# A change to a kernel

A Trainium2 kernel in raw Bass. Each change is traced through the code before it is run; then its result is given, and at the end why.

## The kernel

This version passes the check below.

~~~python
from contextlib import ExitStack
import concourse.bass as bass
from concourse import mybir
F32 = mybir.dt.float32
F32R = mybir.dt.float32r
ALU = mybir.AluOpType
ACT = mybir.ActivationFunctionType
AX_X = mybir.AxisListType.X
P = 128
D = 256
DK = D // P
S = 256
IT = S // P
H = 16
DH = 64
DA = H * DH
PAIRS = H // 2
HALF = PAIRS // 2
LEAD = 2
RING = 4
T_LAG, O_LAG, A_LAG = 2, 3, 4
X_STEP = PAIRS - LEAD - 1
STAGES = 4
EPS = 1e-5
SCALE = DH ** -0.5
DFF = 4 * D
FT = DFF // P
WCOLS = 2048
FILL, START, STEADY, LAST, DRAIN = ("nxt",), ("cur", "nxt"), ("prv", "cur", "nxt"), ("prv", "cur"), ("prv",)
LEFT, RIGHT = slice(0, DH), slice(DH, 2 * DH)
class Units:
    def __init__(self, x_units, batches):
        self.order = [unit for m in range(PAIRS) for units in units_of(m, x_units) for unit in units]
        self.batches = batches
        self.before_loop = self._size(FILL) + self._size(START)
        self.total = self.before_loop + (batches - 2) * len(self.order) + self._size(LAST) + self._size(DRAIN)
        assert len(self.order) % 2 == 0
    def _size(self, parts):
        return sum(part in parts for _, part in self.order)
    def _ahead(self, t, parts):
        if parts in (FILL, START):
            return self._size(FILL) if parts == START else 0
        if parts == DRAIN:
            return self.total - self._size(DRAIN)
        return self.before_loop
    def _place(self, unit, parts):
        return [u for u, part in self.order if part in parts].index(unit)
    def through(self, t, unit, parts):
        n = self._ahead(t, parts) + self._place(unit, parts) + 1
        return (t - 1) * len(self.order) + n if parts in (STEADY, LAST) else n
    def ahead(self, t, parts):
        n = self._ahead(t, parts)
        return (t - 1) * len(self.order) + n if parts in (STEADY, LAST) else n
    def through_qk(self, t, m, parts):
        if m >= LEAD:
            return self.through(t, ("qk", m), parts)
        before = [u for u, part in self.order if part in (FILL if parts == START else STEADY)]
        return self.ahead(t, parts) - (len(before) - before.index(("qk", m)) - 1)
    def bank(self, unit, parts):
        return (self._ahead(None, parts) + self._place(unit, parts)) % 2
def units_of(m, x_units):
    other = [(("v", 0, 1), "cur"), (("wo", 0, 0), "prv"), (("wo", 0, 1), "prv"), (("v", 1, 0), "cur"),
             (("v", 1, 1), "cur"), (("wo", 1, 0), "prv"), (("wo", 1, 1), "prv"), (("v", 0, 0), "nxt")][m]
    qk = (("qk", m + LEAD), "cur") if m < PAIRS - LEAD else (("qk", m + LEAD - PAIRS), "nxt")
    o = (("o", m - O_LAG), "cur") if m >= O_LAG else (("o", m - O_LAG + PAIRS), "prv")
    x = [(("x", i), "nxt") for i in range(x_units if m == X_STEP else 0)]
    return [other, qk] + x[:1], [o] + x[1:]
def pair_behind(t, m, lag, parts):
    if m >= lag:
        return (t, m - lag) if "cur" in parts else None
    return (t - 1, m - lag + PAIRS) if "prv" in parts else None
def batch_of(t, part):
    return t - 1 if part == "prv" else t if part == "cur" else t + 1
def at_least(eng, sem, value):
    if not (isinstance(value, int) and value <= 0):
        eng.wait_ge(sem, value)
def over_batches(eng, batches, iteration, unroll=1):
    iteration(-1, FILL, 1)
    iteration(0, START, 0)
    with eng.Fori(1, batches - unroll, unroll) as t:
        for i in range(unroll):
            iteration(t + i if i else t, STEADY, (1 + i) % 2)
    iteration(batches - 1, LAST, 1)
    iteration(batches, DRAIN, 0)
def block_kernel(nc, x, ctx, ln1_g, ln1_b, ln2_g, ln2_b, ln3_g, ln3_b, sa_wq, sa_wk, sa_wv, sa_wo, sa_bo,
                 ca_wq, ca_wk, ca_wv, ca_wo, ca_bo, ff_w1, ff_b1, ff_w2, ff_b2, out):
    B = x.shape[0]
    DC = ctx.shape[2]
    stack = ExitStack()
    with stack:
        def sb(name, shape, dt=F32):
            return stack.enter_context(nc.sbuf_tensor(name, shape, dt))
        def psum(name, shape):
            return stack.enter_context(nc.psum_tensor(name, shape, F32))
        def sem(name):
            return stack.enter_context(nc.semaphore(name))
        x_sa = nc.dram_tensor("x_sa_dram", (B, S, D), F32).ap()
        x_ca = nc.dram_tensor("x_ca_dram", (B, S, D), F32).ap()
        s_ps = psum("s_ps", [P, 2, 2, IT * S])
        pt_ps = psum("pt_ps", [P, 2, 2 * S])
        unit_ps = psum("unit_ps", [P, 2, 2 * S])
        w_hi = sb("w_hi", [P, 4, WCOLS], F32R)
        w_lo = sb("w_lo", [P, 4, WCOLS], F32R)
        w_stage = sb("w_stage", [P, STAGES, WCOLS])
        ln_gain = sb("ln_gain", [P, 3, D])
        ln_bias = sb("ln_bias", [P, 3, D])
        b1_col = sb("b1_col", [P, 2 * FT])
        out_bias = sb("out_bias", [P, 3, D])
        ident = sb("ident", [P, P])
        neg_half = sb("neg_half", [P, IT])
        eps = sb("eps", [P, IT])
        x_ln = sb("x_ln", [P, IT, D])
        x_n = sb("x_n", [P, IT, D])
        ctx_in = sb("ctx_in", [P, IT, DK * P])
        x_res = sb("x_res", [P, IT, D])
        x_rb = sb("x_rb", [P, IT, D])
        x_out = sb("x_out", [P, IT, D])
        bn = sb("bn", [P, IT, 6])
        mean_var = sb("mean_var", [P, IT, 2])
        var_eps = sb("var_eps", [P, IT])
        rstd = sb("rstd", [P, IT])
        hT_hi = sb("hT_hi", [P, 2, DK, S], F32R)
        hT_lo = sb("hT_lo", [P, 2, DK, S], F32R)
        qk_hi = sb("qk_hi", [P, RING, 2, S], F32R)
        qk_lo = sb("qk_lo", [P, RING, 2, S], F32R)
        v_hl = sb("v_hl", [P, IT, H, 2 * DH], F32R)
        probs = sb("probs", [P, 2, 2 * IT, S])
        neg_max = sb("neg_max", [P, 2, 2 * IT])
        row_sum = sb("row_sum", [P, 2, 2 * IT])
        row_inv = sb("row_inv", [P, 2, 2 * IT])
        pT_hi = sb("pT_hi", [P, 2, 2, 2 * S], F32R)
        pT_lo = sb("pT_lo", [P, 2, 2, 2 * S], F32R)
        o_lo = sb("o_lo", [DH, 2, 2 * S])
        o_sum = sb("o_sum", [P, 2, S])
        hid = o_sum
        a_hi = sb("a_hi", [P, PAIRS, S], F32R)
        a_lo = sb("a_lo", [P, PAIRS, S], F32R)
        gate = sb("gate", [P, 2, S])
        const_ready = sem("const_ready")
        ident_zero = sem("ident_zero")
        param_ld = sem("param_ld")
        stage_ld = [sem(f"stage_ld{i}") for i in range(STAGES)]
        w_hi_done = sem("w_hi_done")
        w_done = sem("w_done")
        class NormSemaphores:
            def __init__(self, name):
                self.x_ld = sem(f"{name}_x_ld")
                self.res_ld = sem(f"{name}_res_ld")
                self.stored = sem(f"{name}_stored")
                self.bn_done = sem(f"{name}_bn_done")
                self.stats_done = sem(f"{name}_stats_done")
                self.scaled = sem(f"{name}_scaled")
                self.eps_done = sem(f"{name}_eps_done")
                self.rstd_ready = sem(f"{name}_rstd_ready")
                self.ln_done = sem(f"{name}_ln_done")
                self.x_full = sem(f"{name}_x_full")
                self.x_hi = sem(f"{name}_x_hi")
                self.xrb_done = sem(f"{name}_xrb_done")
        class AttentionPass(NormSemaphores):
            def __init__(self, name, norm, x_in, x_to, has_ctx, weights, w0, before):
                super().__init__(name)
                self.norm, self.x_in, self.x_to, self.weights, self.w0, self.before = norm, x_in, x_to, weights, w0, before
                self.has_ctx = has_ctx
                self.kv = 1 if has_ctx else 0
                self.x_parts = [(0, range(DK)), (1, range(DK))] if has_ctx else [(0, range(k, k + 1)) for k in range(DK)]
                self.units = Units(len(self.x_parts), B)
                self.ctx_ld = sem(f"{name}_ctx_ld")
                self.qk_full = sem(f"{name}_qk_full")
                self.qk_hi = sem(f"{name}_qk_hi")
                self.v_full = sem(f"{name}_v_full")
                self.v_hi = sem(f"{name}_v_hi")
                self.s_full = sem(f"{name}_s_full")
                self.max_done = sem(f"{name}_max_done")
                self.exp_done = sem(f"{name}_exp_done")
                self.inv_done = sem(f"{name}_inv_done")
                self.norm_done = sem(f"{name}_norm_done")
                self.pt_full = sem(f"{name}_pt_full")
                self.pt_hi = sem(f"{name}_pt_hi")
                self.pt_lo = sem(f"{name}_pt_lo")
                self.o_full = sem(f"{name}_o_full")
                self.o_bot = sem(f"{name}_o_bot")
                self.a_hi_done = sem(f"{name}_a_hi_done")
                self.a_done = sem(f"{name}_a_done")
                self.wo_full = sem(f"{name}_wo_full")
                self.unit_done = sem(f"{name}_unit_done")
        class FeedForwardPass(NormSemaphores):
            def __init__(self, name, norm, x_in):
                super().__init__(name)
                self.norm, self.x_in, self.has_ctx = norm, x_in, False
                self.x_lo = sem(f"{name}_x_lo")
                self.p_full = sem(f"{name}_p_full")
                self.gate_done = sem(f"{name}_gate_done")
                self.hid_done = sem(f"{name}_hid_done")
                self.u_hi = sem(f"{name}_u_hi")
                self.u_lo = sem(f"{name}_u_lo")
                self.w2_full = sem(f"{name}_w2_full")
                self.y_done = sem(f"{name}_y_done")
        sa = AttentionPass("sa", 0, x, x_sa, False, [(sa_wq, SCALE), (sa_wk, 1.0), (sa_wv, 1.0), (sa_wo, 1.0)], 0, None)
        ca = AttentionPass("ca", 1, x_sa, x_ca, True, [(ca_wq, SCALE), (ca_wk, 1.0), (ca_wv, 1.0), (ca_wo, 1.0)], 4, sa)
        ff = FeedForwardPass("ff", 2, x_ca)
        passes = (sa, ca)
        after = {sa: ca, ca: ff}
        w1_v = ff_w1.rearrange("(k p) n -> p k n", p=P)
        staged = [(w, scale, slot) for ph in passes for slot, (w, scale) in enumerate(ph.weights)]
        staged += [(w1_v[:, 0, :], 1.0, 0), (w1_v[:, 1, :], 1.0, 1), (ff_w2, 1.0, 2)]
        assert DC - P == P // 2
        def w_pieces(n):
            w = staged[n][0]
            if w.shape[0] == P:
                return [(w, slice(0, P), slice(0, WCOLS))]
            if w.shape[0] == DC:
                return [(w[0:P, :], slice(0, P), slice(0, DA)), (w[P:, :], LEFT, slice(DA, 2 * DA)), (w[P:, :], RIGHT, slice(DA, 2 * DA))]
            return [(w.rearrange("(k p) n -> p k n", p=P), slice(0, P), slice(0, WCOLS))]
        def weights_after(ph):
            return range(ph.w0 + 4, min(ph.w0 + 8, len(staged)))
        def tiles(a):
            return a.rearrange("(i p) d -> p i d", p=P)
        def f32(a):
            return a.bitcast(F32)
        block = stack.enter_context(nc.Block())
        @block.sync
        def _(sp):
            def load_weight(n):
                if n >= STAGES:
                    sp.wait_ge(w_done, n - STAGES + 1)
                for w, rows, cols in w_pieces(n):
                    dst = w_stage[rows, n % STAGES, cols]
                    if len(w.shape) == 3:
                        dst = dst.rearrange("p (k n) -> p k n", k=w.shape[1])
                    sp.dma_start(dst, w).then_inc(stage_ld[n % STAGES], 16)
            def load_inputs(ph, b):
                at_least(sp, ph.ln_done, b)
                sp.dma_start(x_ln[:], tiles(ph.x_in[b])).then_inc(ph.x_ld, 16)
                if ph.has_ctx:
                    at_least(sp, ph.x_full, len(ph.x_parts) * b)
                    sp.dma_start(ctx_in[:, :, 0:DC], tiles(ctx[b])).then_inc(ph.ctx_ld, 16)
                    sp.dma_start(ctx_in[:, :, DC:], tiles(ctx[b])[:, :, P:]).then_inc(ph.ctx_ld, 16)
            def attention(ph):
                def iteration(t, parts, _parity):
                    if "nxt" in parts and not (ph.before and parts == FILL):
                        load_inputs(ph, t + 1)
                    if parts == FILL and not ph.before:
                        for n in range(4):
                            load_weight(n)
                    if parts == START:
                        for n in weights_after(ph):
                            load_weight(n)
                    if parts == DRAIN:
                        sp.wait_ge(ph.ln_done, B)
                        load_inputs(after[ph], 0)
                    if "prv" in parts:
                        sp.wait_ge(ph.unit_done, ph.units.through(t, ("wo", 1, 1), parts))
                        sp.dma_start(tiles(ph.x_to[t - 1]), x_out[:]).then_inc(ph.stored, 16)
                        sp.wait_ge(ph.stored, 16 * t)
                    if "cur" in parts:
                        at_least(sp, ph.xrb_done, t)
                        sp.dma_start(x_res[:], tiles(ph.x_in[t])).then_inc(ph.res_ld, 16)
                over_batches(sp, B, iteration)
            for i, (g, b) in enumerate(((ln1_g, ln1_b), (ln2_g, ln2_b), (ln3_g, ln3_b))):
                sp.dma_start(ln_gain[:, i, :], g.unsqueeze(0).broadcast_to([P, D])).then_inc(param_ld, 16)
                sp.dma_start(ln_bias[:, i, :], b.unsqueeze(0).broadcast_to([P, D])).then_inc(param_ld, 16)
            sp.dma_start(b1_col[:], ff_b1.rearrange("(k p) -> p k", p=P),
                             allow_slow_non_contiguous=True).then_inc(param_ld, 16)
            for i, b in enumerate((sa_bo, ca_bo, ff_b2)):
                sp.dma_start(out_bias[:, i, :], b.unsqueeze(0).broadcast_to([P, D])).then_inc(param_ld, 16)
            for ph in passes:
                attention(ph)
            def iteration(t, parts, _parity):
                if "nxt" in parts and parts != FILL:
                    load_inputs(ff, t + 1)
                if "prv" in parts:
                    sp.wait_ge(ff.y_done, IT * t)
                    sp.dma_start(tiles(out[t - 1]), x_out[:]).then_inc(ff.stored, 16)
                    sp.wait_ge(ff.stored, 16 * t)
                if "cur" in parts:
                    at_least(sp, ff.xrb_done, t)
                    sp.dma_start(x_res[:], tiles(x_ca[t])).then_inc(ff.res_ld, 16)
            over_batches(sp, B, iteration, unroll=2)
            sp.wait_ge(ff.stored, 16 * B)
        @block.tensor
        def _(pe):
            def three(a_hi, a_lo, b_hi, b_lo):
                return [(a_hi, b_hi), (a_hi, b_lo), (a_lo, b_hi)]
            def product(dst, terms, start=True, stop=True):
                for n, (a, b) in enumerate(terms):
                    last = nc.tensor.matmul(dst, a, b, start=start and n == 0, stop=stop and n == len(terms) - 1)
                return last
            def attention(ph):
                def scores(t, m, parts):
                    g = t * PAIRS + m
                    r = m % RING
                    pe.wait_ge(ph.unit_done, ph.units.through_qk(t, m, parts))
                    at_least(pe, ph.exp_done, g - 1)
                    for it in range(IT):
                        rows = slice(it * P, (it + 1) * P)
                        for n, (q, k) in enumerate(((qk_hi, qk_hi), (qk_hi, qk_lo), (qk_lo, qk_hi))):
                            for hd, part in enumerate((LEFT, RIGHT)):
                                last = nc.tensor.matmul(s_ps[:, m % 2, hd, it * S:(it + 1) * S], q[part, r, 0, rows],
                                                        k[part, r, 1, :], start=n == 0, stop=n == 2)
                    last.then_inc(ph.s_full, 1)
                def transpose_probs(t, m):
                    g = t * PAIRS + m
                    pe.wait_ge(ph.norm_done, g + 1)
                    at_least(pe, ph.pt_lo, g)
                    for hd in range(2):
                        for jt in range(IT):
                            for it in range(IT):
                                last = nc.tensor.transpose(pt_ps[:, hd, jt * S + it * P:jt * S + (it + 1) * P],
                                                           probs[:, m % 2, hd * IT + it, jt * P:(jt + 1) * P], ident[:])
                    last.then_inc(ph.pt_full, 1)
                def projection(slot, cols, side, tokens):
                    terms = []
                    for k in range(DK):
                        w = slice(k * DA + cols.start, k * DA + cols.stop)
                        if side == 1 and k == DK - 1:
                            terms += [(w_hi[:, slot, w], hT_hi[:, side, k, tokens]), (w_lo[LEFT, slot, w], hT_hi[LEFT, side, k, tokens])]
                        else:
                            terms += three(w_hi[:, slot, w], w_lo[:, slot, w], hT_hi[:, side, k, tokens], hT_lo[:, side, k, tokens])
                    return terms
                def run_unit(t, parts, unit, part):
                    b = batch_of(t, part)
                    if unit[0] in ("qk", "v") and part == "nxt":
                        pe.wait_ge(ph.unit_done, ph.units.through(t, ("x", len(ph.x_parts) - 1), parts))
                    bank = unit_ps[:, ph.units.bank(unit, parts), :]
                    at_least(pe, ph.unit_done, ph.units.through(t, unit, parts) - 2)
                    if unit[0] == "qk":
                        m = unit[1]
                        if parts == FILL and m == 0:
                            pe.wait_ge(w_done, ph.w0 + 2)
                        cols = slice(m * P, (m + 1) * P)
                        product(bank[:, 0:S], projection(0, cols, 0, slice(0, S)))
                        product(bank[:, S:2 * S], projection(1, cols, ph.kv, slice(0, S))).then_inc(ph.qk_full, 1)
                    elif unit[0] == "wo":
                        _, half, it = unit
                        pe.wait_ge(ph.a_done, b * PAIRS + (half + 1) * HALF)
                        rows = slice(it * P, (it + 1) * P)
                        product(bank[:, 0:D],
                                [term for m in range(half * HALF, (half + 1) * HALF)
                                 for term in three(a_hi[:, m, rows], a_lo[:, m, rows], w_hi[:, 3, m * D:(m + 1) * D],
                                                   w_lo[:, 3, m * D:(m + 1) * D])]).then_inc(ph.wo_full, 1)
                    elif unit[0] == "o":
                        m = unit[1]
                        pe.wait_ge(ph.pt_lo, b * PAIRS + m + 1)
                        for hd in range(2):
                            for n, (jt, pT) in enumerate((jt, pT) for jt in range(IT) for pT in (pT_hi, pT_lo)):
                                last = nc.tensor.matmul(bank[:, hd * S:(hd + 1) * S], v_hl[:, jt, 2 * m + hd, :],
                                                        pT[:, m % 2, hd, jt * S:(jt + 1) * S], start=n == 0, stop=n == 3)
                        last.then_inc(ph.o_full, 1)
                    elif unit[0] == "v":
                        _, c, jt = unit
                        if parts == FILL and jt == 0:
                            pe.wait_ge(w_done, ph.w0 + 3)
                        rows = slice(jt * P, (jt + 1) * P)
                        cols = slice(c * HALF * P, (c + 1) * HALF * P)
                        product(bank, [(h, w) for w, h in projection(2, cols, ph.kv, rows)]).then_inc(ph.v_full, 1)
                    else:
                        i = unit[1]
                        side, chunks = ph.x_parts[i]
                        if side == 1:
                            pe.wait_ge(ph.ctx_ld, 32 * (b + 1))
                        elif i == 0:
                            pe.wait_ge(ph.ln_done, b + 1)
                        src = (x_n, ctx_in)[side]
                        for n, k in enumerate(chunks):
                            for it in range(IT):
                                last = nc.tensor.transpose(bank[:, n * S + it * P:n * S + (it + 1) * P],
                                                           src[:, it, k * P:(k + 1) * P], ident[:])
                        last.then_inc(ph.x_full, 1)
                def iteration(t, parts, _parity):
                    if parts == FILL and ph.before:
                        pe.wait_ge(ph.before.unit_done, ph.before.units.total)
                    if parts == START:
                        pe.wait_ge(w_done, ph.w0 + 4)
                    for m in range(PAIRS):
                        before, behind = units_of(m, len(ph.x_parts))
                        if "cur" in parts:
                            scores(t, m, parts)
                        for unit in before:
                            if unit[1] in parts:
                                run_unit(t, parts, *unit)
                        if pair := pair_behind(t, m, T_LAG, parts):
                            transpose_probs(*pair)
                        for unit in behind:
                            if unit[1] in parts:
                                run_unit(t, parts, *unit)
                over_batches(pe, B, iteration)
            pe.wait_ge(const_ready, 3)
            for ph in passes:
                attention(ph)
            def hidden(t, m, parity):
                g = t * FT + m
                if m == 0:
                    pe.wait_ge(ff.x_lo, t + 1)
                at_least(pe, ff.hid_done, g - 3)
                for half in range(2):
                    cols = slice(half * DFF + m * P, half * DFF + (m + 1) * P)
                    last = product(s_ps[:, m % 4 // 2, m % 2, half * S:(half + 1) * S],
                                   [term for k in range(DK) for term in three(w_hi[:, k, cols], w_lo[:, k, cols],
                                                                              hT_hi[:, parity, k, :], hT_lo[:, parity, k, :])])
                last.then_inc(ff.p_full, 1)
            def down(b, m):
                pe.wait_ge(ff.u_lo, b * FT + m + 1)
                if m == 0:
                    at_least(pe, ff.y_done, IT * b)
                for it, bank in enumerate((unit_ps[:, 0, :], unit_ps[:, 1, :])):
                    rows = slice(it * P, (it + 1) * P)
                    last = product(bank[:, 0:D], three(a_hi[:, m, rows], a_lo[:, m, rows],
                                                       w_hi[:, 2, m * D:(m + 1) * D], w_lo[:, 2, m * D:(m + 1) * D]),
                                   start=m == 0, stop=m == FT - 1)
                    if m == FT - 1:
                        last.then_inc(ff.w2_full, 1)
            def iteration(t, parts, parity):
                if parts == START:
                    pe.wait_ge(w_done, len(staged))
                for m in range(FT):
                    if "cur" in parts:
                        hidden(t, m, parity)
                    if m == FT - 2 and "nxt" in parts:
                        pe.wait_ge(ff.ln_done, t + 2)
                        for k in range(DK):
                            for it in range(IT):
                                last = nc.tensor.transpose(pt_ps[:, 0, k * S + it * P:k * S + (it + 1) * P],
                                                           x_n[:, it, k * P:(k + 1) * P], ident[:])
                        last.then_inc(ff.x_full, 1)
                    if m < 2 and "prv" in parts:
                        down(t - 1, m + FT - 2)
                    if m >= 2 and "cur" in parts:
                        down(t, m - 2)
            over_batches(pe, B, iteration, unroll=2)
        @block.scalar
        def _(act):
            def split_weight(n):
                act.wait_ge(stage_ld[n % STAGES], 16 * sum(len(w_pieces(k)) for k in range(n % STAGES, n + 1, STAGES)))
                _, scale, slot = staged[n]
                nc.scalar.activation(w_hi[:, slot, :], w_stage[:, n % STAGES, :], ACT.Copy, scale=scale).then_inc(w_hi_done, 1)
            def attention(ph):
                def split_probs(t, m):
                    act.wait_ge(ph.pt_full, t * PAIRS + m + 1)
                    nc.scalar.copy(pT_hi[:, m % 2, :, :], pt_ps[:]).then_inc(ph.pt_hi, 1)
                def split_heads(t, m, parts):
                    done = ph.units.ahead(t, parts) if m == PAIRS - A_LAG else ph.units.through(t, ("o", m), parts)
                    act.wait_ge(ph.unit_done, done)
                    nc.scalar.copy(a_hi[:, m, :], o_sum[:, m % 2, :]).then_inc(ph.a_hi_done, 1)
                def exponentials(t, m):
                    act.wait_ge(ph.max_done, t * PAIRS + m + 1)
                    for r in range(2 * IT):
                        op = nc.scalar.activation(probs[:, m % 2, r, :], s_ps[:, m % 2, r // IT, r % IT * S:(r % IT + 1) * S],
                                                  ACT.Exp, bias=neg_max[:, m % 2, r:r + 1],
                                                  accum_out=row_sum[:, m % 2, r:r + 1])
                    op.then_inc(ph.exp_done, 1)
                def split_unit(t, parts, unit, part):
                    b = batch_of(t, part)
                    bank = unit_ps[:, ph.units.bank(unit, parts), :]
                    if unit[0] == "qk":
                        act.wait_ge(ph.qk_full, b * PAIRS + unit[1] + 1)
                        nc.scalar.copy(qk_hi[:, unit[1] % RING, :, :], bank.rearrange("p (a s) -> p a s", a=2)).then_inc(ph.qk_hi, 1)
                    elif unit[0] == "o":
                        act.wait_ge(ph.o_full, b * PAIRS + unit[1] + 1)
                        nc.scalar.copy(o_lo[:, unit[1] % 2, :], bank[DH:P, :]).then_inc(ph.o_bot, 1)
                    elif unit[0] == "v":
                        _, c, jt = unit
                        act.wait_ge(ph.v_full, 4 * b + 2 * c + jt + 1)
                        nc.scalar.copy(v_hl[:, jt, c * PAIRS:(c + 1) * PAIRS, LEFT],
                                       bank.rearrange("p (h d) -> p h d", d=DH)).then_inc(ph.v_hi, 1)
                    elif unit[0] == "x":
                        i = unit[1]
                        side, chunks = ph.x_parts[i]
                        act.wait_ge(ph.x_full, len(ph.x_parts) * b + i + 1)
                        nc.scalar.copy(hT_hi[:, side, chunks.start:chunks.stop, :],
                                       bank[:, 0:len(chunks) * S].rearrange("p (k s) -> p k s", s=S)).then_inc(ph.x_hi, 1)
                def iteration(t, parts, _parity):
                    if parts == FILL and not ph.before:
                        for n in range(4):
                            split_weight(n)
                    for m in range(PAIRS):
                        before, behind = units_of(m, len(ph.x_parts))
                        if pair := pair_behind(t, m, 1, parts):
                            exponentials(*pair)
                        if pair := pair_behind(t, m, A_LAG, parts):
                            split_heads(t, pair[1], parts)
                        for unit in before:
                            if unit[1] in parts:
                                split_unit(t, parts, *unit)
                        if pair := pair_behind(t, m, T_LAG, parts):
                            split_probs(*pair)
                        for unit in behind:
                            if unit[1] in parts:
                                split_unit(t, parts, *unit)
                        if parts == DRAIN and m < 3:
                            if m == 0:
                                act.wait_ge(ph.unit_done, ph.units.through(B - 1, ("qk", PAIRS - 1), LAST))
                            split_weight(weights_after(ph)[m])
                        if parts == DRAIN and m == PAIRS - 1 and len(weights_after(ph)) > 3:
                            act.wait_ge(ph.unit_done, ph.units.total)
                            split_weight(weights_after(ph)[3])
                over_batches(act, B, iteration)
            act.wait_ge(param_ld, 16 * 10)
            for ph in passes:
                attention(ph)
            def gelu(t, m):
                g = t * FT + m
                act.wait_ge(ff.p_full, g + 1)
                at_least(act, ff.hid_done, g - 1)
                nc.scalar.activation(gate[:, m % 2, :], s_ps[:, m % 4 // 2, m % 2, S:2 * S], ACT.Gelu,
                                     bias=b1_col[:, FT + m:FT + m + 1]).then_inc(ff.gate_done, 1)
            def hidden_hi(t, m):
                act.wait_ge(ff.hid_done, t * FT + m + 1)
                nc.scalar.copy(a_hi[:, m, :], hid[:, m % 2, :]).then_inc(ff.u_hi, 1)
            def iteration(t, parts, parity):
                for m in range(FT):
                    if "cur" in parts:
                        gelu(t, m)
                        if m:
                            hidden_hi(t, m - 1)
                        if m == FT - 1:
                            hidden_hi(t, m)
                    if m == FT - 2 and "nxt" in parts:
                        act.wait_ge(ff.x_full, t + 2)
                        nc.scalar.copy(hT_hi[:, 1 - parity, :, :], pt_ps[:, 0, :].rearrange("p (k s) -> p k s", s=S)).then_inc(ff.x_hi, 1)
            over_batches(act, B, iteration, unroll=2)
        @block.vector
        def _(dve):
            def split_weight(n):
                dve.wait_ge(w_hi_done, n + 1)
                _, scale, slot = staged[n]
                nc.vector.scalar_tensor_tensor(w_lo[:, slot, :], w_stage[:, n % STAGES, :], scale, f32(w_hi[:, slot, :]),
                                               ALU.mult, ALU.subtract).then_inc(w_done, 1)
            def norm_statistics(ph, b):
                dve.wait_ge(ph.x_ld, 16 * (b + 1))
                for it in range(IT):
                    op = nc.vector.bn_stats(bn[:, it, :], x_ln[:, it, :])
                op.then_inc(ph.bn_done, 1)
            def norm_moments(ph, b):
                for it in range(IT):
                    op = nc.vector.bn_aggr(mean_var[:, it, :], bn[:, it, :])
                op.then_inc(ph.stats_done, 1)
                dve.wait_ge(ph.stats_done, b + 1)
                for it in range(IT):
                    op = nc.vector.scalar_tensor_tensor(x_n[:, it, :], x_ln[:, it, :], mean_var[:, it, 0:1], ln_gain[:, ph.norm, :],
                                                        ALU.subtract, ALU.mult)
                op.then_inc(ph.scaled, 1)
            def normalise(ph, b):
                dve.wait_ge(ph.scaled, b + 1)
                dve.wait_ge(ph.rstd_ready, b + 1)
                for it in range(IT):
                    op = nc.vector.scalar_tensor_tensor(x_n[:, it, :], x_n[:, it, :], rstd[:, it:it + 1], ln_bias[:, ph.norm, :],
                                                        ALU.mult, ALU.add)
                op.then_inc(ph.ln_done, 1)
            def attention(ph):
                def maxima(t, m):
                    dve.wait_ge(ph.s_full, t * PAIRS + m + 1)
                    nc.vector.tensor_reduce(neg_max[:, m % 2, :], s_ps[:, m % 2, :, :].rearrange("p h (i j) -> p (h i) j", j=S),
                                            AX_X, ALU.max, negate=True).then_inc(ph.max_done, 1)
                def invert_sums(t, m):
                    dve.wait_ge(ph.exp_done, t * PAIRS + m + 1)
                    nc.vector.reciprocal(row_inv[:, m % 2, :], row_sum[:, m % 2, :]).then_inc(ph.inv_done, 1)
                def split_probs(t, m):
                    dve.wait_ge(ph.pt_hi, t * PAIRS + m + 1)
                    nc.vector.tensor_tensor(pT_lo[:, m % 2, :, :], pt_ps[:], f32(pT_hi[:, m % 2, :, :]),
                                            ALU.subtract).then_inc(ph.pt_lo, 1)
                def finish_unit(t, parts, unit, part):
                    b = batch_of(t, part)
                    bank = unit_ps[:, ph.units.bank(unit, parts), :]
                    if unit[0] == "qk":
                        r = unit[1] % RING
                        dve.wait_ge(ph.qk_hi, b * PAIRS + unit[1] + 1)
                        op = nc.vector.tensor_tensor(qk_lo[:, r, :, :], bank.rearrange("p (a s) -> p a s", a=2),
                                                     f32(qk_hi[:, r, :, :]), ALU.subtract)
                    elif unit[0] == "o":
                        g = b * PAIRS + unit[1]
                        dve.wait_ge(ph.o_bot, g + 1)
                        at_least(dve, ph.a_done, g - 1)
                        for hd, part in enumerate((LEFT, RIGHT)):
                            cols = slice(hd * S, (hd + 1) * S)
                            op = nc.vector.tensor_tensor(o_sum[part, unit[1] % 2, :], bank[LEFT, cols], o_lo[:, unit[1] % 2, cols], ALU.add)
                    elif unit[0] == "v":
                        _, c, jt = unit
                        dve.wait_ge(ph.v_hi, 4 * b + 2 * c + jt + 1)
                        heads = slice(c * PAIRS, (c + 1) * PAIRS)
                        op = nc.vector.tensor_tensor(v_hl[:, jt, heads, RIGHT], bank.rearrange("p (h d) -> p h d", d=DH),
                                                     f32(v_hl[:, jt, heads, LEFT]), ALU.subtract)
                    elif unit[0] == "x":
                        i = unit[1]
                        side, chunks = ph.x_parts[i]
                        dve.wait_ge(ph.x_hi, len(ph.x_parts) * b + i + 1)
                        for n, k in enumerate(chunks):
                            half = side == 1 and k == DK - 1
                            rows = RIGHT if half else slice(0, P)
                            dst = hT_hi if half else hT_lo
                            op = nc.vector.tensor_tensor(dst[rows, side, k, :], bank[rows, n * S:(n + 1) * S],
                                                         f32(hT_hi[rows, side, k, :]), ALU.subtract)
                    else:
                        _, half, it = unit
                        dve.wait_ge(ph.wo_full, 4 * b + 2 * half + it + 1)
                        if half == 0:
                            dve.wait_ge(ph.xrb_done, b + 1)
                            op = nc.vector.tensor_tensor(x_out[:, it, :], bank[:, 0:D], x_rb[:, it, :], ALU.add)
                        else:
                            dve.wait_ge(ph.unit_done, ph.units.through(t, ("wo", 0, it), parts))
                            op = nc.vector.tensor_tensor(x_out[:, it, :], bank[:, 0:D], x_out[:, it, :], ALU.add)
                    op.then_inc(ph.unit_done, 1)
                def iteration(t, parts, _parity):
                    prepared = parts == FILL and ph.before
                    for m in range(PAIRS):
                        before, behind = units_of(m, len(ph.x_parts))
                        if m == 2 and "nxt" in parts and not prepared:
                            dve.wait_ge(ph.bn_done, t + 2)
                        if "cur" in parts:
                            maxima(t, m)
                        if m == 2 and "nxt" in parts and not prepared:
                            norm_moments(ph, t + 1)
                        if pair := pair_behind(t, m, 1, parts):
                            invert_sums(*pair)
                        for unit in before:
                            if unit[1] in parts:
                                finish_unit(t, parts, *unit)
                        if m == 1 and "nxt" in parts and not prepared:
                            norm_statistics(ph, t + 1)
                        if m == 3 and "nxt" in parts and not prepared:
                            normalise(ph, t + 1)
                            if parts == FILL:
                                for n in range(4):
                                    split_weight(n)
                        if pair := pair_behind(t, m, T_LAG, parts):
                            split_probs(*pair)
                        for unit in behind:
                            if unit[1] in parts:
                                finish_unit(t, parts, *unit)
                        if parts == DRAIN and m < 3:
                            split_weight(weights_after(ph)[m])
                        if parts == DRAIN and m == 3:
                            norm_statistics(after[ph], 0)
                            dve.wait_ge(after[ph].bn_done, 1)
                            norm_moments(after[ph], 0)
                        if parts == DRAIN and m == HALF:
                            normalise(after[ph], 0)
                        if parts == DRAIN and m == PAIRS - 1 and len(weights_after(ph)) > 3:
                            split_weight(weights_after(ph)[3])
                over_batches(dve, B, iteration)
            dve.wait_ge(param_ld, 16 * 10)
            for ph in passes:
                attention(ph)
            def gated(t, m):
                g = t * FT + m
                dve.wait_ge(ff.gate_done, g + 1)
                at_least(dve, ff.u_lo, g - 1)
                nc.vector.scalar_tensor_tensor(hid[:, m % 2, :], s_ps[:, m % 4 // 2, m % 2, 0:S], b1_col[:, m:m + 1],
                                               gate[:, m % 2, :], ALU.add, ALU.mult).then_inc(ff.hid_done, 1)
            def iteration(t, parts, parity):
                for m in range(FT):
                    nxt = "nxt" in parts and parts != FILL
                    if m == 3 and nxt:
                        dve.wait_ge(ff.bn_done, t + 2)
                    if "cur" in parts:
                        gated(t, m)
                    if m == 3 and nxt:
                        norm_moments(ff, t + 1)
                    if m == 1 and "prv" in parts:
                        dve.wait_ge(ff.xrb_done, t)
                        for it, bank in enumerate((unit_ps[:, 0, :], unit_ps[:, 1, :])):
                            dve.wait_ge(ff.w2_full, IT * (t - 1) + it + 1)
                            nc.vector.tensor_tensor(x_out[:, it, :], bank[:, 0:D], x_rb[:, it, :], ALU.add).then_inc(ff.y_done, 1)
                    if m == 2 and nxt:
                        norm_statistics(ff, t + 1)
                    if m == 4 and nxt:
                        normalise(ff, t + 1)
                    if m == FT - 2 and "nxt" in parts:
                        dve.wait_ge(ff.x_hi, t + 2)
                        nc.vector.tensor_tensor(hT_lo[:, 1 - parity, :, :], pt_ps[:, 0, :].rearrange("p (k s) -> p k s", s=S),
                                                f32(hT_hi[:, 1 - parity, :, :]), ALU.subtract).then_inc(ff.x_lo, 1)
            over_batches(dve, B, iteration, unroll=2)
        @block.gpsimd
        def _(pool):
            nc.gpsimd.memset(neg_half[:], -0.5).then_inc(const_ready, 1)
            nc.gpsimd.memset(eps[:], EPS).then_inc(const_ready, 1)
            nc.gpsimd.memset(ident[:], 0.0).then_inc(ident_zero, 1)
            pool.wait_ge(ident_zero, 1)
            nc.gpsimd.affine_select(out=ident[:], in_=ident[:], compare_op=ALU.not_equal, fill=1.0, base=0,
                                    pattern=[[-1, P]], channel_multiplier=1).then_inc(const_ready, 1)
            pool.wait_ge(const_ready, 3)
            pool.wait_ge(param_ld, 16 * 10)
            def deviation(ph, b):
                pool.wait_ge(ph.stats_done, b + 1)
                nc.gpsimd.tensor_tensor(var_eps[:], mean_var[:, :, 1], eps[:], ALU.add).then_inc(ph.eps_done, 1)
                pool.wait_ge(ph.eps_done, b + 1)
                nc.gpsimd.tensor_tensor(rstd[:], var_eps[:], neg_half[:], ALU.pow).then_inc(ph.rstd_ready, 1)
            def residual(ph, b, bias):
                pool.wait_ge(ph.res_ld, 16 * (b + 1))
                nc.gpsimd.tensor_tensor(x_rb[:], x_res[:], out_bias[:, bias:bias + 1, :].broadcast_to([P, IT, D]),
                                        ALU.add).then_inc(ph.xrb_done, 1)
            def attention(ph):
                def split_heads(b, m):
                    pool.wait_ge(ph.a_hi_done, b * PAIRS + m + 1)
                    nc.gpsimd.tensor_tensor(a_lo[:, m, :], o_sum[:, m % 2, :], f32(a_hi[:, m, :]), ALU.subtract).then_inc(ph.a_done, 1)
                def normalise(t, m):
                    pool.wait_ge(ph.inv_done, t * PAIRS + m + 1)
                    nc.gpsimd.tensor_tensor(probs[:, m % 2, :, :], probs[:, m % 2, :, :],
                                            row_inv[:, m % 2, :].unsqueeze(2).broadcast_to([P, 2 * IT, S]),
                                            ALU.mult).then_inc(ph.norm_done, 1)
                def iteration(t, parts, _parity):
                    for m in range(PAIRS):
                        if pair := pair_behind(t, m, 1, parts):
                            normalise(*pair)
                        if pair := pair_behind(t, m, A_LAG, parts):
                            split_heads(*pair)
                        if m == 0 and "prv" in parts:
                            residual(ph, t - 1, ph.norm)
                        if m == 2 and "nxt" in parts and not (ph.before and parts == FILL):
                            deviation(ph, t + 1)
                        if m == 3 and parts == DRAIN:
                            deviation(after[ph], 0)
                over_batches(pool, B, iteration)
            for ph in passes:
                attention(ph)
            def hidden_lo(t, m):
                pool.wait_ge(ff.u_hi, t * FT + m + 1)
                nc.gpsimd.tensor_tensor(a_lo[:, m, :], hid[:, m % 2, :], f32(a_hi[:, m, :]), ALU.subtract).then_inc(ff.u_lo, 1)
            def iteration(t, parts, parity):
                for m in range(FT):
                    if "cur" in parts:
                        hidden_lo(t, m)
                    if m == 5 and "cur" in parts:
                        residual(ff, t, 2)
                    if m == 3 and "nxt" in parts and parts != FILL:
                        deviation(ff, t + 1)
            over_batches(pool, B, iteration, unroll=2)
_INS = ["x", "ctx_768"] + ["L0_xattn_" + n for n in (
    "ln1_g ln1_b ln2_g ln2_b ln3_g ln3_b sa_wq sa_wk sa_wv sa_wo sa_bo ca_wq ca_wk ca_wv ca_wo ca_bo "
    "ff_w1 ff_b1 ff_w2 ff_b2").split()]
def kernel(**inputs):
    import numpy as _np
    import concourse.bacc as _bacc
    from concourse import mybir as _mybir
    from concourse.bass_utils import run_bass_kernel_spmd as _run
    nc = _bacc.Bacc("TRN2", target_bir_lowering=False, num_devices=1)
    arrays, args = {}, []
    for name in _INS:
        a = _np.ascontiguousarray(inputs[name])
        arrays[f"in_{name}_dram"] = a
        args.append(nc.dram_tensor(f"in_{name}_dram", a.shape, _mybir.dt.from_np(a.dtype), kind="ExternalInput").ap())
    shape = arrays["in_x_dram"].shape
    args.append(nc.dram_tensor("out_dram", shape, F32, kind="ExternalOutput").ap())
    block_kernel(nc, *args)
    r = _run(nc, [arrays], core_ids=[0])
    return r.results[0]["out_dram"]
~~~

## The check

Each version is built for the chip and then run in the instruction-level simulator with its race detector on. The run must end, and the outputs must be finite and agree with the reference within bounds. A version can fail by a data race, a semaphore race, a deadlock, NaN or inf, wrong values, a read of memory that it has not written, or a refusal by the build. The simulator fills memory that was never written with NaN and refuses most reads of bytes that still belong to an earlier tile.

## Change 1, to the kernel above

~~~diff
--- before.py
+++ after.py
@@ -21,6 +21,7 @@
 T_LAG, O_LAG, A_LAG = 2, 3, 4
 X_STEP = PAIRS - LEAD - 1
 STAGES = 4
+FIRST_SPLITS = (X_STEP - 1, X_STEP, X_STEP + 1, X_STEP + 2)
 EPS = 1e-5
 SCALE = DH ** -0.5
 DFF = 4 * D
@@ -63,8 +64,10 @@
              (("v", 1, 1), "cur"), (("wo", 1, 0), "prv"), (("wo", 1, 1), "prv"), (("v", 0, 0), "nxt")][m]
     qk = (("qk", m + LEAD), "cur") if m < PAIRS - LEAD else (("qk", m + LEAD - PAIRS), "nxt")
     o = (("o", m - O_LAG), "cur") if m >= O_LAG else (("o", m - O_LAG + PAIRS), "prv")
-    x = [(("x", i), "nxt") for i in range(x_units if m == X_STEP else 0)]
-    return [other, qk] + x[:1], [o] + x[1:]
+    if m != X_STEP:
+        return [other, qk], [o]
+    x = [(("x", i), "nxt") for i in range(x_units)]
+    return [qk, other] + x[:1], x[1:] + [o]
 def pair_behind(t, m, lag, parts):
     if m >= lag:
         return (t, m - lag) if "cur" in parts else None
@@ -138,6 +141,7 @@
         gate = sb("gate", [P, 2, S])
         const_ready = sem("const_ready")
         ident_zero = sem("ident_zero")
+        norm_ld = sem("norm_ld")
         param_ld = sem("param_ld")
         stage_ld = [sem(f"stage_ld{i}") for i in range(STAGES)]
         w_hi_done = sem("w_hi_done")
@@ -237,11 +241,8 @@
                     sp.dma_start(ctx_in[:, :, DC:], tiles(ctx[b])[:, :, P:]).then_inc(ph.ctx_ld, 16)
             def attention(ph):
                 def iteration(t, parts, _parity):
-                    if "nxt" in parts and not (ph.before and parts == FILL):
+                    if "nxt" in parts and parts != FILL:
                         load_inputs(ph, t + 1)
-                    if parts == FILL and not ph.before:
-                        for n in range(4):
-                            load_weight(n)
                     if parts == START:
                         for n in weights_after(ph):
                             load_weight(n)
@@ -256,11 +257,17 @@
                         at_least(sp, ph.xrb_done, t)
                         sp.dma_start(x_res[:], tiles(ph.x_in[t])).then_inc(ph.res_ld, 16)
                 over_batches(sp, B, iteration)
-            for i, (g, b) in enumerate(((ln1_g, ln1_b), (ln2_g, ln2_b), (ln3_g, ln3_b))):
-                sp.dma_start(ln_gain[:, i, :], g.unsqueeze(0).broadcast_to([P, D])).then_inc(param_ld, 16)
-                sp.dma_start(ln_bias[:, i, :], b.unsqueeze(0).broadcast_to([P, D])).then_inc(param_ld, 16)
+            def load_norm(i, g, b):
+                sp.dma_start(ln_gain[:, i, :], g.unsqueeze(0).broadcast_to([P, D])).then_inc(norm_ld, 16)
+                sp.dma_start(ln_bias[:, i, :], b.unsqueeze(0).broadcast_to([P, D])).then_inc(norm_ld, 16)
+            load_inputs(sa, 0)
+            load_norm(0, ln1_g, ln1_b)
+            for n in range(4):
+                load_weight(n)
+            load_norm(1, ln2_g, ln2_b)
+            load_norm(2, ln3_g, ln3_b)
             sp.dma_start(b1_col[:], ff_b1.rearrange("(k p) -> p k", p=P),
-                             allow_slow_non_contiguous=True).then_inc(param_ld, 16)
+                         allow_slow_non_contiguous=True).then_inc(param_ld, 16)
             for i, b in enumerate((sa_bo, ca_bo, ff_b2)):
                 sp.dma_start(out_bias[:, i, :], b.unsqueeze(0).broadcast_to([P, D])).then_inc(param_ld, 16)
             for ph in passes:
@@ -469,9 +476,6 @@
                         nc.scalar.copy(hT_hi[:, side, chunks.start:chunks.stop, :],
                                        bank[:, 0:len(chunks) * S].rearrange("p (k s) -> p k s", s=S)).then_inc(ph.x_hi, 1)
                 def iteration(t, parts, _parity):
-                    if parts == FILL and not ph.before:
-                        for n in range(4):
-                            split_weight(n)
                     for m in range(PAIRS):
                         before, behind = units_of(m, len(ph.x_parts))
                         if pair := pair_behind(t, m, 1, parts):
@@ -486,6 +490,8 @@
                         for unit in behind:
                             if unit[1] in parts:
                                 split_unit(t, parts, *unit)
+                        if parts == FILL and not ph.before and m in FIRST_SPLITS:
+                            split_weight(FIRST_SPLITS.index(m))
                         if parts == DRAIN and m < 3:
                             if m == 0:
                                 act.wait_ge(ph.unit_done, ph.units.through(B - 1, ("qk", PAIRS - 1), LAST))
@@ -494,9 +500,9 @@
                             act.wait_ge(ph.unit_done, ph.units.total)
                             split_weight(weights_after(ph)[3])
                 over_batches(act, B, iteration)
-            act.wait_ge(param_ld, 16 * 10)
             for ph in passes:
                 attention(ph)
+            act.wait_ge(param_ld, 16 * 4)
             def gelu(t, m):
                 g = t * FT + m
                 act.wait_ge(ff.p_full, g + 1)
@@ -534,6 +540,10 @@
                 for it in range(IT):
                     op = nc.vector.bn_aggr(mean_var[:, it, :], bn[:, it, :])
                 op.then_inc(ph.stats_done, 1)
+                if ph is sa and isinstance(b, int) and b == 0:
+                    dve.wait_ge(norm_ld, 16 * 2)
+                if ph is not sa and isinstance(b, int) and b == 0:
+                    dve.wait_ge(norm_ld, 16 * 6)
                 dve.wait_ge(ph.stats_done, b + 1)
                 for it in range(IT):
                     op = nc.vector.scalar_tensor_tensor(x_n[:, it, :], x_ln[:, it, :], mean_var[:, it, 0:1], ln_gain[:, ph.norm, :],
@@ -607,8 +617,6 @@
                             dve.wait_ge(ph.bn_done, t + 2)
                         if "cur" in parts:
                             maxima(t, m)
-                        if m == 2 and "nxt" in parts and not prepared:
-                            norm_moments(ph, t + 1)
                         if pair := pair_behind(t, m, 1, parts):
                             invert_sums(*pair)
                         for unit in before:
@@ -616,16 +624,17 @@
                                 finish_unit(t, parts, *unit)
                         if m == 1 and "nxt" in parts and not prepared:
                             norm_statistics(ph, t + 1)
+                        if m == 2 and "nxt" in parts and not prepared:
+                            norm_moments(ph, t + 1)
                         if m == 3 and "nxt" in parts and not prepared:
                             normalise(ph, t + 1)
-                            if parts == FILL:
-                                for n in range(4):
-                                    split_weight(n)
                         if pair := pair_behind(t, m, T_LAG, parts):
                             split_probs(*pair)
                         for unit in behind:
                             if unit[1] in parts:
                                 finish_unit(t, parts, *unit)
+                        if parts == FILL and not ph.before and m in FIRST_SPLITS:
+                            split_weight(FIRST_SPLITS.index(m))
                         if parts == DRAIN and m < 3:
                             split_weight(weights_after(ph)[m])
                         if parts == DRAIN and m == 3:
@@ -637,9 +646,9 @@
                         if parts == DRAIN and m == PAIRS - 1 and len(weights_after(ph)) > 3:
                             split_weight(weights_after(ph)[3])
                 over_batches(dve, B, iteration)
-            dve.wait_ge(param_ld, 16 * 10)
             for ph in passes:
                 attention(ph)
+            dve.wait_ge(param_ld, 16 * 4)
             def gated(t, m):
                 g = t * FT + m
                 dve.wait_ge(ff.gate_done, g + 1)
@@ -678,13 +687,14 @@
             nc.gpsimd.affine_select(out=ident[:], in_=ident[:], compare_op=ALU.not_equal, fill=1.0, base=0,
                                     pattern=[[-1, P]], channel_multiplier=1).then_inc(const_ready, 1)
             pool.wait_ge(const_ready, 3)
-            pool.wait_ge(param_ld, 16 * 10)
             def deviation(ph, b):
                 pool.wait_ge(ph.stats_done, b + 1)
                 nc.gpsimd.tensor_tensor(var_eps[:], mean_var[:, :, 1], eps[:], ALU.add).then_inc(ph.eps_done, 1)
                 pool.wait_ge(ph.eps_done, b + 1)
                 nc.gpsimd.tensor_tensor(rstd[:], var_eps[:], neg_half[:], ALU.pow).then_inc(ph.rstd_ready, 1)
             def residual(ph, b, bias):
+                if ph is sa and isinstance(b, int) and b == 0:
+                    pool.wait_ge(param_ld, 16 * 4)
                 pool.wait_ge(ph.res_ld, 16 * (b + 1))
                 nc.gpsimd.tensor_tensor(x_rb[:], x_res[:], out_bias[:, bias:bias + 1, :].broadcast_to([P, IT, D]),
                                         ALU.add).then_inc(ph.xrb_done, 1)
~~~

### Trace

1. Hunks in order.
 - `FIRST_SPLITS` = (4, 5, 6, 7), since `X_STEP` = 8-2-1 = 5.
 - `units_of`: at m == 5 the order becomes qk, wo, x0 | remaining x, o.
 - New semaphore `norm_ld`.
 - SP: `load_inputs(sa, 0)`, `load_norm(0)`, the weights, `load_norm(1)`, `load_norm(2)`, then `b1_col` and three `out_bias` loads on `param_ld`.
 - ACT: `w_hi` splits move to the end of FILL steps 4..7. The `param_ld` wait moves behind the attention passes with value 64.
 - DVE: `norm_ld` waits inside `norm_moments`. `norm_moments` moves behind the `before` units of m == 2. Splits move to FILL steps 4..7. The `param_ld` wait moves and becomes 64.
 - Pool: the leading `param_ld` wait goes, and a conditional one enters `residual`.

2. Unit order. The self-attention pass keeps 8*3+2 = 26 units, which is even, so `bank` parity holds across iterations. PE, ACT and DVE all walk `units_of`, and `through` and `bank` derive from the same list. At m = 5 of a steady trip the order is qk7 cur, wo(1,0) prv, x0, x1, o2. Can x0 overwrite `hT_hi` under qk7? PE runs qk7 first, and MATMULs complete in program order, so the `x_full` that ACT awaits comes after qk7's reads. v(1,1) cur, at m = 4, is earlier still. Closed.

3. Do the lagged waits still name the right count? ACT's `split_heads` for pair 2 runs at m = 6 and waits `through(t, ("o", 2), parts)`, which places o2 after x1. Pair 4 is handled at m = 0 of the next trip with `ahead`. Its o4 is at m = 7, a step whose order is unchanged, so that count covers it. wo(1,0) needs `a_done` for pair 7 of the previous batch. o7 is at m = 2 and its heads are split at m = 3, before m = 5. Closed.

4. First splits. In FILL, PE runs x0, x1 (m = 5), qk0 and o-less step 6, then v(0,0) and qk1 (m = 7). qk0 waits `w_done` 2. Splits 0 and 1 come at the ends of m = 4 and m = 5 on ACT and DVE, and split 1 needs only the x units, which need no weights. v(0,0) waits `w_done` 3. Split 2 follows qk0's finish at m = 6, and PE issues qk0 before v(0,0). START waits 4. Split 3 ends m = 7, after v(0,0) and qk1, and neither of those needs weight 3. No cycle. `load_weight` 4 and up waits `w_done` from 1 onward in START, as the stage reuse needs.

5. First inputs. `load_inputs(sa, 0)` is issued once, because the loop's call is now barred in FILL. `x_ld` reaches 16 and `norm_statistics(sa, 0)` waits 16. For `ca`, DRAIN of `sa` still loads batch 0. Closed.

6. Moved `norm_moments`. At m = 2, t = 1, DVE first finishes wo(0,1) prv (needs `xrb_done`, made by Pool at m = 0) and qk4. Pool's `deviation` at m = 2 then waits `stats_done`. Everything DVE needs before that point comes from Pool steps m <= 1, or from Pool work ahead of `deviation` in m = 2. o7's `a_done` is g-1, pair 5, split at Pool m = 1. No cycle. `bn_done` is awaited before `bn_aggr`, and `stats_done` before `mean_var` is read. `x_n` of the earlier batch was transposed before `x_hi`, which DVE has already awaited. Closed.

7. `norm_ld`. The increments are `load_norm(0, ...)`: 16+16, then `load_norm(1, ...)` and `load_norm(2, ...)`: 64 more, 96 in all. SP waits on nothing between them; the `load_weight(n)` calls for n = 0..3 skip their wait, since `n >= STAGES` is false. The first read is guarded by `dve.wait_ge(norm_ld, 16 * 2)`. Can 32 arrive other than from the ln1 pair? The DMA page of the Trainium skill says each DMA's 16 is made of single +1s from up to 16 engines that finish independently. It also says that with two DMAs in flight on one semaphore a later one's early completions can fill the count. Six DMAs of 128 partitions are in flight here. Eight engines that have finished four of them supply 32 while the other eight have landed nothing of `ln_gain[:, 0, :]`. The sequence of weight DMAs between them does not help, as no wait separates them.

8. Does another wait close it? Before the `ln_gain` read, DVE waits `x_ld`, `bn_done`, `norm_ld` and `stats_done`. Only `norm_ld` concerns the parameter DMAs. `x_ld` is from an earlier DMA. So the wait of 32 can be met by different increments, and the read of `ln_gain[:, 0, :]` rests on it. The wait of 96 for later passes is a full total and is sound. The other DMA semaphores do not show this shape: `x_ld`, `res_ld` and `stage_ld` each gate the next load on a consumer, and `ctx_ld` is awaited for its whole pair.

9. `out_bias` on Pool. The new guard is `if ph is sa and isinstance(b, int) and b == 0`. `residual(ph, t - 1, ph.norm)` needs "prv", absent in FILL and START. Its first call is the `Fori` trip t = 1, where t is a runtime value, so `isinstance(b, int)` is false and no wait is emitted. At LAST b = B-2, an int but 0 only when B = 2. B is not printed, so B > 3 leaves `param_ld` unwaited on Pool throughout. `res_ld` comes from a later DMA on the same SP queue, and the same page says completion is not FIFO per issuing engine. The read of `out_bias[:, 0:1, :]` then has no `param_ld` wait in front of it, only the `res_ld` wait.

10. Other removed waits. ACT attention reads no parameter. `b1_col` is read by `gelu` and `gated` after waits of 64, and `param_ld` now has 1 + 3 = 4 DMAs, a full total. `ln_bias` in `normalise` shares the `norm_ld` story: for `sa` batch 0 it hangs on the same 32.

11. Weighing. The unit reorder, the split schedule and the moved moments hold. One DMA ordering does not: the partial wait `norm_ld` >= 32 with six increments outstanding, met in the very first FILL iteration whatever B is. It is a wait that different increments can satisfy, so a semaphore race is the likely first report. A data race is the alternative label. A pass would need DMAs on one queue to be treated as ordered.

Verdict before the run: it fails with a semaphore race (chance of passing: 9 in 100).

### Result

The version failed with a semaphore race.

~~~text
SemaphoreRace: DVE (I-5094) waits for semaphore $102 norm_ld >= 32, which can be met by SP (I-53) (incremented it to 16), SP (I-54) (incremented it to 32) and also by SP (I-60) (incremented it to 64), SP (I-61) (incremented it to 80): on hardware the wait may pass after either.
~~~

## Trying a fix

Step 7 found this fault: `norm_ld` >= 32 may be met by I-60 and I-61, likely the `ln2` pair, instead of I-53 and I-54. Each pair needs its own semaphore. Step 9's unemitted `param_ld` guard becomes an unconditional wait before the first `residual`.

~~~diff
--- before.py
+++ after.py
@@ -142,5 +142,5 @@
         const_ready = sem("const_ready")
         ident_zero = sem("ident_zero")
-        norm_ld = sem("norm_ld")
+        norm_ld = [sem(f"norm_ld{i}") for i in range(3)]
         param_ld = sem("param_ld")
         stage_ld = [sem(f"stage_ld{i}") for i in range(STAGES)]
@@ -259,6 +259,6 @@
                 over_batches(sp, B, iteration)
             def load_norm(i, g, b):
-                sp.dma_start(ln_gain[:, i, :], g.unsqueeze(0).broadcast_to([P, D])).then_inc(norm_ld, 16)
-                sp.dma_start(ln_bias[:, i, :], b.unsqueeze(0).broadcast_to([P, D])).then_inc(norm_ld, 16)
+                sp.dma_start(ln_gain[:, i, :], g.unsqueeze(0).broadcast_to([P, D])).then_inc(norm_ld[i], 16)
+                sp.dma_start(ln_bias[:, i, :], b.unsqueeze(0).broadcast_to([P, D])).then_inc(norm_ld[i], 16)
             load_inputs(sa, 0)
             load_norm(0, ln1_g, ln1_b)
@@ -541,8 +541,6 @@
                     op = nc.vector.bn_aggr(mean_var[:, it, :], bn[:, it, :])
                 op.then_inc(ph.stats_done, 1)
-                if ph is sa and isinstance(b, int) and b == 0:
-                    dve.wait_ge(norm_ld, 16 * 2)
-                if ph is not sa and isinstance(b, int) and b == 0:
-                    dve.wait_ge(norm_ld, 16 * 6)
+                if isinstance(b, int) and b == 0:
+                    dve.wait_ge(norm_ld[ph.norm], 16 * 2)
                 dve.wait_ge(ph.stats_done, b + 1)
                 for it in range(IT):
@@ -694,6 +692,4 @@
                 nc.gpsimd.tensor_tensor(rstd[:], var_eps[:], neg_half[:], ALU.pow).then_inc(ph.rstd_ready, 1)
             def residual(ph, b, bias):
-                if ph is sa and isinstance(b, int) and b == 0:
-                    pool.wait_ge(param_ld, 16 * 4)
                 pool.wait_ge(ph.res_ld, 16 * (b + 1))
                 nc.gpsimd.tensor_tensor(x_rb[:], x_res[:], out_bias[:, bias:bias + 1, :].broadcast_to([P, IT, D]),
@@ -720,4 +716,6 @@
                         if m == 3 and parts == DRAIN:
                             deviation(after[ph], 0)
+                        if m == PAIRS - 1 and parts == START and not ph.before:
+                            pool.wait_ge(param_ld, 16 * 4)
                 over_batches(pool, B, iteration)
             for ph in passes:
~~~

Each norm semaphore receives exactly two increments of 16, so 32 is its full total. All three batch-0 calls pass a Python 0, so each wait is emitted. Pool now waits for all 64 of `param_ld` before any `residual`, and SP issues those loads without waiting on an engine, so no cycle arises. Two more semaphores are needed, which should fit. The main remaining risk is a hidden ordering fault in the moved splits or units. Chance of passing: 88 in 100.

The patched version passed the check.

The run confirms that the patched version passes the check; it was not run on a chip. The patch cures the fault and gives up no part of the change. The Pool wait was not tested alone. "likely the `ln2` pair" is false: counts 64 and 80 are the `ln2` bias and the `ln3` gain. "Each pair needs its own semaphore" is too strong: as the loads are issued, only the ln1 pair, awaited in part, must be apart from the rest.

## Why change 1 failed

The deciding rule comes from the message and matches the DMA page of the Trainium skill: with several DMAs in flight on one semaphore, only the full total shows that all data landed.

In the original kernel DVE, ACT and Pool waited for the full 160 of ten DMAs before any attention work.

The unemitted guard of step 9 has its own rule. A Python test such as `isinstance(b, int)` is decided when the kernel is built, so in a `Fori` trip where `t` is a runtime value it emits no wait. A wait that is needed has to stand on the path ahead of the first read; the `param_ld` wait now does, at the end of START.

A chip can be harmed: the same page reports stale partitions on trn2 from this sharing. Whether these sizes and timings would show it was not run.

The trace in hindsight. Step 7 decided it, and the message confirms the shared count. Step 8 rightly ruled out the other waits in front of the read.

Step 9's guard was unemitted in the failing version if B is above 3, and nothing was reported for it. The patched version does not have that guard: `pool.wait_ge(param_ld, 16 * 4)` stands at the end of START, with no test on `b`. B is not printed, and the step said so. The patched version leaves the unit order, split schedule and moved moments of steps 2 to 6 in place, so its pass settles those doubts for the check.

To carry over. When a change moves DMAs onto a new semaphore and waits for part of them, list every increment of that semaphore that the wait does not count: each must be ordered after the wait, or after the increments that the wait counts. Where nothing orders them so, the wait must be for the full total, or the DMAs must be split over more semaphores. Where a guard tests `isinstance(b, int)`, check whether the first call passes a loop register.
